# Online-softmax bookkeeping of the cross-attention: row bias and rescale factor moved from the vector engine to the scalar engine

A Trainium2 kernel in raw Bass, reviewed for correctness before it was run.

## The reference

~~~python
import numpy as np
import jax
import jax.numpy as jnp
def _softmax(x, axis=-1):
    return jax.nn.softmax(x, axis=axis)
def _gelu(x):
    return jax.nn.gelu(x, approximate=True)
def _silu(x):
    return jax.nn.silu(x)
def _sigmoid(x):
    return jax.nn.sigmoid(x)
def _layernorm(x, axis=-1, eps=1e-05):
    m = jnp.mean(x, axis=axis, keepdims=True)
    v = jnp.var(x, axis=axis, keepdims=True)
    return (x - m) / jnp.sqrt(v + eps)
def _scatter_add(tgt, idx, src, axis=0):
    return tgt.at[idx].add(src)
def _segment_sum(src, seg, n):
    return jax.ops.segment_sum(src, seg, n)
kernel_name = 'mk_perceiver_d1_seqx_r2_c2c347'
def setup_inputs(seed: int=0):
    np.random.seed(seed)
    _w = jnp.asarray
    def _rec_inputs():
        import jax
        import jax.numpy as jnp
        _rk = jax.random.key(seed)
        x = 7.22e-05 + 1 * jax.random.normal(jax.random.fold_in(_rk, 1), (8, 128, 512), jnp.float32)
        _lenS = 128 - jax.random.randint(jax.random.fold_in(_rk, 7), (8,), 0, max(1, 128 // 4) + 1, jnp.int32)
        _lenS2 = 2048 - jax.random.randint(jax.random.fold_in(_rk, 8), (8,), 0, max(1, 2048 // 4) + 1, jnp.int32)
        _ctx_768P = jax.random.normal(jax.random.fold_in(_rk, 11), (8, 16, 384), jnp.float32)
        _ctx_768c = jax.random.dirichlet(jax.random.fold_in(_rk, 511), 0.3 * jnp.ones((16,), jnp.float32), (8, 2048))
        _ctx_768t = jnp.einsum('bsk,bkd->bsd', _ctx_768c, _ctx_768P)
        _ctx_768t = _ctx_768t * jax.lax.rsqrt(jnp.mean(jnp.square(_ctx_768t)) + 1e-12) * 0.953939
        ctx_768 = -0.000191848 + 0.999787 * (_ctx_768t + 0.3 * jax.random.normal(jax.random.fold_in(_rk, 611), (8, 2048, 384), jnp.float32))
        return (x, ctx_768)
    x, ctx_768 = _rec_inputs()
    def _L0_xattn_setup():
        import jax, jax.numpy as jnp
        import numpy as np
        HEADS = 8
        DIM_HEAD = 64
        SCALE = DIM_HEAD ** (-0.5)
        key = jax.random.key(seed)
        ks = jax.random.split(key, 7)
        B, Nq, Nc = (4, 1024, 1024)
        Dq, Dc = (512, 384)
        inner = HEADS * DIM_HEAD
        x = jax.random.normal(ks[0], (B, Nq, Dq), dtype=jnp.float32)
        context = jax.random.normal(ks[1], (B, Nc, Dc), dtype=jnp.float32)
        Wq = jax.random.normal(ks[2], (Dq, inner), dtype=jnp.float32) * Dq ** (-0.5)
        Wk = jax.random.normal(ks[3], (Dc, inner), dtype=jnp.float32) * Dc ** (-0.5)
        Wv = jax.random.normal(ks[4], (Dc, inner), dtype=jnp.float32) * Dc ** (-0.5)
        Wo = jax.random.normal(ks[5], (inner, Dq), dtype=jnp.float32) * inner ** (-0.5)
        bo = jax.random.normal(ks[6], (Dq,), dtype=jnp.float32) * 0.01
        return {'x': x, 'context': context, 'Wq': Wq, 'Wk': Wk, 'Wv': Wv, 'Wo': Wo, 'bo': bo}
    _L0_xattn_all = _L0_xattn_setup()
    _L0_xattn_in = {k: v for k, v in _L0_xattn_all.items() if k in ('Wq', 'Wk', 'Wv', 'Wo', 'bo')}
    del _L0_xattn_all
    def _L0_attn_setup():
        import jax, jax.numpy as jnp
        import numpy as np
        B, T, D = (8, 1024, 512)
        K_SIZE = 512
        key = jax.random.key(seed)
        ks = jax.random.split(key, 4)
        s = 0.02
        return {'minibatch': jax.random.normal(ks[0], (B, T, D), dtype=jnp.float32), 'Wq': jax.random.normal(ks[1], (D, K_SIZE), dtype=jnp.float32) * s, 'bq': jnp.zeros((K_SIZE,), dtype=jnp.float32), 'Wk': jax.random.normal(ks[2], (D, K_SIZE), dtype=jnp.float32) * s, 'bk': jnp.zeros((K_SIZE,), dtype=jnp.float32), 'Wv': jax.random.normal(ks[3], (D, D), dtype=jnp.float32) * s, 'bv': jnp.zeros((D,), dtype=jnp.float32)}
    _L0_attn_all = _L0_attn_setup()
    _L0_attn_in = {k: v for k, v in _L0_attn_all.items() if k in ('Wq', 'bq', 'Wk', 'bk', 'Wv', 'bv')}
    del _L0_attn_all
    def _L0_ffn_setup():
        import jax, jax.numpy as jnp
        import numpy as np
        EXP_W, MAN_W = (4, 3)
        EXP_MAC, MAN_MAC = (5, 10)
        B, S, D = (8, 1024, 512)
        H = 4 * D
        def float_quantize(x, exp, man):
            bias = 2 ** (exp - 1) - 1
            min_exp = 1 - bias
            max_val = (2.0 - 2.0 ** (-man)) * 2.0 ** bias
            ax = jnp.abs(x)
            e = jnp.floor(jnp.log2(jnp.where(ax > 0, ax, 1.0)))
            e = jnp.maximum(e, float(min_exp))
            scale = jnp.exp2(e - man)
            q = jnp.round(x / scale) * scale
            q = jnp.where(jnp.abs(q) > max_val, jnp.sign(x) * jnp.inf, q)
            return jnp.where(ax == 0, x, q)
        key = jax.random.key(seed)
        k = jax.random.split(key, 5)
        return {'x': jax.random.normal(k[0], (B, S, D), dtype=jnp.float32), 'w1': jax.random.normal(k[1], (H, D), dtype=jnp.float32) * 0.02, 'b1': jax.random.normal(k[2], (H,), dtype=jnp.float32) * 0.02, 'w2': jax.random.normal(k[3], (D, H), dtype=jnp.float32) * 0.02, 'b2': jax.random.normal(k[4], (D,), dtype=jnp.float32) * 0.02}
    _L0_ffn_all = _L0_ffn_setup()
    _L0_ffn_in = {k: v for k, v in _L0_ffn_all.items() if k in ('w1', 'b1', 'w2', 'b2')}
    del _L0_ffn_all
    return {'x': x, 'ctx_768': ctx_768, 'L0_xattn_Wq': _L0_xattn_in['Wq'], 'L0_xattn_Wk': _L0_xattn_in['Wk'], 'L0_xattn_Wv': _L0_xattn_in['Wv'], 'L0_xattn_Wo': _L0_xattn_in['Wo'], 'L0_xattn_bo': _L0_xattn_in['bo'], 'L0_attn_Wq': _L0_attn_in['Wq'], 'L0_attn_bq': _L0_attn_in['bq'], 'L0_attn_Wk': _L0_attn_in['Wk'], 'L0_attn_bk': _L0_attn_in['bk'], 'L0_attn_Wv': _L0_attn_in['Wv'], 'L0_attn_bv': _L0_attn_in['bv'], 'L0_ffn_w1': _L0_ffn_in['w1'], 'L0_ffn_b1': _L0_ffn_in['b1'], 'L0_ffn_w2': _L0_ffn_in['w2'], 'L0_ffn_b2': _L0_ffn_in['b2']}
def reference(x, ctx_768, L0_xattn_Wq, L0_xattn_Wk, L0_xattn_Wv, L0_xattn_Wo, L0_xattn_bo, L0_attn_Wq, L0_attn_bq, L0_attn_Wk, L0_attn_bk, L0_attn_Wv, L0_attn_bv, L0_ffn_w1, L0_ffn_b1, L0_ffn_w2, L0_ffn_b2):
    import jax
    import jax.numpy as jnp
    def _L0_xattn_ref(x, context, Wq, Wk, Wv, Wo, bo):
        import jax, jax.numpy as jnp
        import numpy as np
        HEADS = 8
        DIM_HEAD = 64
        SCALE = DIM_HEAD ** (-0.5)
        B, Nq, _ = x.shape
        q = (x @ Wq).reshape(B, Nq, HEADS, DIM_HEAD)
        k = (context @ Wk).reshape(B, context.shape[1], HEADS, DIM_HEAD)
        v = (context @ Wv).reshape(B, context.shape[1], HEADS, DIM_HEAD)
        sim = jnp.einsum('bihd,bjhd->bhij', q, k) * SCALE
        attn = jax.nn.softmax(sim, axis=-1)
        out = jnp.einsum('bhij,bjhd->bihd', attn, v)
        out = out.reshape(B, Nq, HEADS * DIM_HEAD)
        return out @ Wo + bo
    def _L0_attn_ref(minibatch, Wq, bq, Wk, bk, Wv, bv):
        import jax, jax.numpy as jnp
        import numpy as np
        B, T, D = (8, 1024, 512)
        K_SIZE = 512
        queries = minibatch @ Wq + bq
        keys = minibatch @ Wk + bk
        values = minibatch @ Wv + bv
        logits = jnp.einsum('bik,bjk->bij', queries, keys)
        t = logits.shape[1]
        causal = jnp.triu(jnp.ones((t, t), dtype=bool), k=1)
        logits = jnp.where(causal[None, :, :], -jnp.inf, logits)
        sqrt_k = jnp.sqrt(jnp.asarray(Wq.shape[1], dtype=logits.dtype))
        probs = jax.nn.softmax(logits, axis=1) / sqrt_k
        read = jnp.einsum('bij,bjv->biv', probs, values)
        return minibatch + read
    def _L0_ffn_ref(x, w1, b1, w2, b2):
        import jax, jax.numpy as jnp
        import numpy as np
        EXP_W, MAN_W = (4, 3)
        EXP_MAC, MAN_MAC = (5, 10)
        B, S, D = (8, 1024, 512)
        H = 4 * D
        def float_quantize(x, exp, man):
            bias = 2 ** (exp - 1) - 1
            min_exp = 1 - bias
            max_val = (2.0 - 2.0 ** (-man)) * 2.0 ** bias
            ax = jnp.abs(x)
            e = jnp.floor(jnp.log2(jnp.where(ax > 0, ax, 1.0)))
            e = jnp.maximum(e, float(min_exp))
            scale = jnp.exp2(e - man)
            q = jnp.round(x / scale) * scale
            q = jnp.where(jnp.abs(q) > max_val, jnp.sign(x) * jnp.inf, q)
            return jnp.where(ax == 0, x, q)
        h = jax.nn.relu(jnp.einsum('bsd,hd->bsh', x, w1) + b1)
        hq = float_quantize(h, EXP_W, MAN_W)
        wq = float_quantize(w2, EXP_W, MAN_W)
        bq = float_quantize(b2, EXP_MAC, MAN_MAC)
        out = jnp.einsum('bsh,dh->bsd', hq, wq) + bq
        out = float_quantize(out, EXP_MAC, MAN_MAC)
        return out
    x = x + _L0_xattn_ref(_layernorm(x, axis=-1), ctx_768, L0_xattn_Wq, L0_xattn_Wk, L0_xattn_Wv, L0_xattn_Wo, L0_xattn_bo)
    x = x + _L0_attn_ref(_layernorm(x, axis=-1), L0_attn_Wq, L0_attn_bq, L0_attn_Wk, L0_attn_bk, L0_attn_Wv, L0_attn_bv)
    x = x + _L0_ffn_ref(_layernorm(x, axis=-1), L0_ffn_w1, L0_ffn_b1, L0_ffn_w2, L0_ffn_b2)
    return x
_drawn_inputs = setup_inputs
def setup_inputs(seed=0):
    import zlib
    import numpy as np
    out = dict(_drawn_inputs(seed))
    spreads = {'L0_attn_bq': (0.0, 0.8), 'L0_attn_bk': (0.0, 0.8), 'L0_attn_bv': (0.0, 0.8)}
    factors = {'L0_xattn_bo': 6.099,
     'L0_attn_Wq': 5.632,
     'L0_attn_Wk': 6.059,
     'L0_attn_Wv': 5.144,
     'L0_ffn_b1': 8.0,
     'L0_ffn_b2': 6.262}
    for name, (base, spread) in spreads.items():
        noise = np.random.default_rng([zlib.crc32(name.encode()), seed]).standard_normal(out[name].shape)
        drawn = base * np.exp(spread * noise) if base else spread * noise
        out[name] = jnp.asarray(drawn.astype(out[name].dtype))
    for name, factor in factors.items():
        out[name] = (out[name] * factor).astype(out[name].dtype)
    return out
~~~

## The kernel before

This version passed the check below.

Parts that the change does not touch are left out, as marked.

~~~python
import concourse.bass as bass
from concourse import mybir
from contextlib import ExitStack
F32 = mybir.dt.float32
F16 = mybir.dt.float16
BF16 = mybir.dt.bfloat16
F8 = mybir.dt.float8e4
ALU = mybir.AluOpType
ACT = mybir.ActivationFunctionType
AX = mybir.AxisListType.X
P = 128
B, T, D = 8, 128, 512
S, DC = 2048, 384
HEADS, DH = 8, 64
PAIRS = HEADS // 2
QUARTERS = 4
QW = S // QUARTERS
JT = QW // P
NJ = S // P
CC = DC // P
DCH = D // P
H = 4 * D
HC = H // P
VW = 2 * DH + 2
W_SCALE = 16.0
W1_SCALE = 32.0
EXP_SCALE = DH ** -0.5 / (W_SCALE * W_SCALE)
SHIFT = 4.0
EPS = 1e-5
MASKED = -3.0e38
SLOTS = B * PAIRS * QUARTERS
STAGES = B * PAIRS
F_RING, H_RING, L_RING, T_RING = 2, 3, 2, 3
DRAIN = 7
EARLY_CTX = 6
BLOCKS = HC // 4
def place(nc, base, spec):
    out = {}
    for name, shape, dt in spec:
        size = mybir.dt.size(dt)
        for n in shape[1:]:
            size *= n
        out[name] = nc.alloc_sbuf_tensor_at(name, shape, dt, offset=base)
        base += (size + 31) // 32 * 32
    return out, base
def perceiver_kernel(nc, x, ctx_t, xwq, xwk, xwv, xwo, xbo, awq, abq, awk, abk, awv, abv,
                     w1_t, b1, w2_t, b2, out):
    base0 = (nc.sbuf_base + 63) // 64 * 64
    keep, q_base = place(nc, base0, [
        ("o_all", [P, B, D], F32),
        ("ident", [P, P], F32), ("causal", [P, P], F32),
        ("bo_row", [P, D], F32), ("bv_row", [P, D], F32), ("b2_row", [P, D], F32),
        ("bq_col", [P, DCH], F32), ("bk_col", [P, DCH], F32), ("b1_col", [P, HC, 1], F32),
        ("b2_half", [P, D], F16),
        ("stats", [P, B, 6], F32), ("mean_var", [P, B, 2], F32), ("rstd", [P, B], F32), ("exponent", [P, B], F32),
        ("q_max", [P, 2, 1], F32), ("floor", [P, 2, 2, 1], F32), ("bias", [P, 2, 2, 1], F32), ("step", [P, 2, 2, 1], F32),
        ("fade", [P, 4, 2, 1], F32), ("acc", [P, 2, VW], F32), ("o_rec", [P, 2, 1], F32), ("o_sum", [P, 2, DH], F32),
    ])
    queries, ctx0_base = place(nc, q_base, [("q_h", [P, PAIRS, B * T], F16), ("q_l", [P, PAIRS, B * T], F16)])
    even, ctx1_base = place(nc, ctx0_base, [
        ("ctx_h0", [P, QUARTERS, CC, QW], F16), ("ctx_l0", [P, QUARTERS, CC, QW], F16)])
    odd, p_base = place(nc, ctx1_base, [
        ("ctx_h1", [P, QUARTERS, CC, QW], F16), ("ctx_l1", [P, QUARTERS, CC, QW], F16)])
    probs, raw_base = place(nc, p_base, [
        ("p_f", [P, F_RING, 2, QW], F32), ("p_h", [P, H_RING, 2, QW], F16), ("p_l", [P, L_RING, 2, QW], F16),
        ("pt_h", [P, T_RING, 2 * JT, T], F16), ("pt_l", [P, T_RING, 2 * JT, T], F16)])
    w_base = nc.sbuf_usable_end // 64 * 64 - 4 * CC * D * 2 - 4 * S * 2 - 2 * NJ * 4 * VW * 2
    staging, _ = place(nc, raw_base, [("raw", [P, 2, CC, QW], F32)])
    weights, k_base = place(nc, w_base, [
        ("wk_h", [P, CC, D], F16), ("wk_l", [P, CC, D], F16), ("wv_h", [P, CC, D], F16), ("wv_l", [P, CC, D], F16)])
    keys, v_base = place(nc, k_base, [("k_h", [P, 2, S], F16), ("k_l", [P, 2, S], F16)])
    values, end = place(nc, v_base, [("v0", [P, NJ, 4, VW], F16), ("v1", [P, NJ, 4, VW], F16)])
    assert end <= nc.sbuf_usable_end
    early_base = v_base + NJ * 4 * VW * 2
    early, early_end = place(nc, early_base, [("wv_raw", [P, CC, D], F32), ("wk_raw", [P, CC, D], F32)])
    assert early_end <= end
    first, first_end = place(nc, ctx1_base, [
        ("x_in", [P, B, D], F32), ("xt_h", [P, DCH, B * T], F16), ("xt_l", [P, DCH, B * T], F16),
        ("wq_raw", [P, DCH, D], F32), ("wq_h", [P, DCH, D], F16), ("wq_l", [P, DCH, D], F16),
    ])
    assert first_end <= raw_base
    late_w, late_w_end = place(nc, ctx0_base, [
        ("wo_h", [P, DCH, D], F16), ("wo_l", [P, DCH, D], F16), ("aq_h", [P, DCH, D], F16), ("aq_l", [P, DCH, D], F16),
        ("ak_h", [P, DCH, D], F16), ("ak_l", [P, DCH, D], F16)])
    assert late_w_end <= ctx1_base
    out_turned, ot_end = place(nc, ctx1_base, [("ot_h", [P, DCH, B * T], F16), ("ot_l", [P, DCH, B * T], F16)])
    assert ot_end <= p_base
    turned, at_end = place(nc, q_base, [("at_h", [P, DCH, B * T], F16), ("at_l", [P, DCH, B * T], F16)])
    assert at_end <= ctx0_base
    attn, attn_end = place(nc, p_base, [
        ("v2", [P, B, D], F32),
        ("logit", [P, 2, T], F32), ("prob", [P, 2, T], F32), ("probn", [P, 2, T], F32),
        ("nmax", [P, B], F32), ("psum_row", [P, B], F32), ("prec", [P, B], F32)])
    assert attn_end <= raw_base
    resid, av_base = place(nc, raw_base, [("xr", [P, B, D], F32)])
    late_v, av_end = place(nc, av_base, [("av_h", [P, DCH, D], F16), ("av_l", [P, DCH, D], F16)])
    assert av_end <= w_base, (av_end, w_base)
    qk, qk_end = place(nc, v_base, [("q2", [P, DCH, B * T], F32), ("k2", [P, DCH, B * T], F32)])
    assert qk_end <= end
    ffn1, ffn1_end = place(nc, w_base, [("w1_h", [P, 4, DCH, P], F16), ("w1_l", [P, 4, DCH, P], F16)])
    assert ffn1_end <= k_base
    ffn_in, ffn_in_end = place(nc, k_base, [
        ("w1_raw", [P, 4, DCH, P], F32), ("w2_raw", [P, 2, D], F32), ("w2_8", [P, 2, D], F8),
        ("h_8", [P, 2, D], F8), ("y16", [P, 2, D], F16)])
    assert ffn_in_end <= v_base
    hidden, _ = place(nc, v_base, [("hq", [P, HC, B, T], BF16)])
    ffn2, ffn2_end = place(nc, ctx0_base, [("w2_b", [P, HC, D], BF16)])
    assert ffn2_end <= ctx1_base
    (o_all, ident, causal, bo_row, bv_row, b2_row, bq_col, bk_col, b1_col, b2_half, stats, mean_var, rstd, exponent,
     q_max, floor, bias, step, fade, acc, o_rec, o_sum) = keep.values()
    q_h, q_l = queries.values()
    ctx_h, ctx_l = [even["ctx_h0"], odd["ctx_h1"]], [even["ctx_l0"], odd["ctx_l1"]]
    p_f, p_h, p_l, pt_h, pt_l = probs.values()
    raw = staging["raw"]
    wk_h, wk_l, wv_h, wv_l = weights.values()
    k_h, k_l = keys.values()
    v = [values["v0"], values["v1"]]
    wv_raw, wk_raw = early.values()
    x_in, xt_h, xt_l, wq_raw, wq_h, wq_l = first.values()
    w_h = [late_w["wo_h"], late_w["aq_h"], late_w["ak_h"], late_v["av_h"]]
    w_l = [late_w["wo_l"], late_w["aq_l"], late_w["ak_l"], late_v["av_l"]]
    w_dram = [xwo, awq, awk, awv]
    ot_h, ot_l = out_turned.values()
    at_h, at_l = turned.values()
    v2, logit, prob, probn, nmax, psum_row, prec = attn.values()
    xr = resid["xr"]
    q2, k2 = qk.values()
    w1_h, w1_l = ffn1.values()
    w1_raw, w2_raw, w2_8, h_8, y16 = ffn_in.values()
    hq, w2_b = hidden["hq"], ffn2["w2_b"]
    head_rows = [slice(0, DH), slice(DH, P)]
    with ExitStack() as ctx:
        def psum(name, shape):
            return ctx.enter_context(nc.psum_tensor(name, shape, F32))
        def sem(name):
            return ctx.enter_context(nc.semaphore(name))
        v_ps, k_ps = psum("v_ps", [P, 512]), psum("k_ps", [P, 512])
        e_ps = [psum("e_ps0", [P, 2, 512]), psum("e_ps1", [P, 2, 512])]
        o_ps = [psum("o_ps0", [P, 512]), psum("o_ps1", [P, 512])]
# ... lines 140 to 150 left out
        wv_hi = sem("wv_hi")
        wv_split = sem("wv_split")
        wk_hi = sem("wk_hi")
        wk_split = sem("wk_split")
        norm_step = sem("norm_step")
        rstd_ready = sem("rstd_ready")
        eps_added = sem("eps_added")
        var_ready = sem("var_ready")
        xn_ready = sem("xn_ready")
        xt_filled = sem("xt_filled")
        xt_hi = sem("xt_hi")
        xt_split = sem("xt_split")
        q_filled = sem("q_filled")
        q_hi = sem("q_hi")
        q_split = sem("q_split")
        raw_landed = [sem(f"raw_landed{i}") for i in range(2)]
        ctx_hi = sem("ctx_hi")
        ctx_split = sem("ctx_split")
        v_ones = sem("v_ones")
        v_filled = sem("v_filled")
        v_hi = sem("v_hi")
        v_split = sem("v_split")
        k_filled = sem("k_filled")
        k_hi = sem("k_hi")
        k_split = sem("k_split")
        e_filled = sem("e_filled")
        e_maxed = sem("e_maxed")
        floor_ready = sem("floor_ready")
        bias_ready = sem("bias_ready")
        step_ready = sem("step_ready")
        fade_ready = sem("fade_ready")
        p_hi = sem("p_hi")
        p_full = sem("p_full")
        p_split = sem("p_split")
        pt_h_landed = [sem(f"pt_h_landed{i}") for i in range(T_RING)]
        pt_l_landed = [sem(f"pt_l_landed{i}") for i in range(T_RING)]
        pv_done = sem("pv_done")
        acc_ready = sem("acc_ready")
        o_rec_ready = sem("o_rec_ready")
        o_sum_ready = sem("o_sum_ready")
        o_ready = sem("o_ready")
        wx_landed = [sem(f"wx_landed{i}") for i in range(2 * CC)]
        wx_hi = sem("wx_hi")
        wx_split = sem("wx_split")
        xr_landed = [sem(f"xr_landed{r}") for r in range(B)]
        tr_filled = sem("tr_filled")
        tr_hi = sem("tr_hi")
        tr_split = sem("tr_split")
        xb_ready = sem("xb_ready")
        acc_filled = sem("acc_filled")
        x1_ready = sem("x1_ready")
        ln_step = sem("ln_step")
        xn2_ready = sem("xn2_ready")
        x1n_ready = sem("x1n_ready")
        mm2_filled = sem("mm2_filled")
        mm2_copied_a = sem("mm2_copied_a")
        mm2_copied_v = sem("mm2_copied_v")
        logit_filled = sem("logit_filled")
        logit_masked = sem("logit_masked")
# ... lines 210 to 231 left out
        E_LAG, X_LAG, PV_LAG = 1, 2, 5
        def stage_of(s):
            return s // QUARTERS, s % QUARTERS
        def pair_of(n):
            return n // PAIRS, n % PAIRS
# ... lines 237 to 252 left out
        def _(sp):
# ... lines 254 to 257 left out
            def load_ctx(i):
                if i >= 2:
                    sp.wait_ge(ctx_split, i - 1)
                b, q = i // QUARTERS, i % QUARTERS
                sp.dma_start(raw[:, i % 2, :, :], ctx_t[b, q].rearrange("c p n -> p c n")).then_inc(raw_landed[i % 2], 16)
            load_ctx(0)
# ... lines 264 to 304 left out
        def _(pe):
            def three_passes(acc, lefts, rights, n):
                (lh, ll), (rh, rl) = lefts, rights
                todo = [(lh, rh, c) for c in range(n)] + [(ll, rh, c) for c in range(n)] + [(lh, rl, c) for c in range(n)]
                for i, (a, m, c) in enumerate(todo):
                    mm = pe.matmul(acc, a(c), m(c), start=(i == 0), stop=(i == len(todo) - 1))
                return mm
            def value_tiles(s):
                b, g, j0 = v_tiles_of(s)
                pe.wait_ge(ctx_split, QUARTERS * b + j0 // JT + 1)
                if s:
                    pe.wait_ge(v_split, s)
# ... lines 317 to 325 left out
            def key_quarter(s):
                n, q = stage_of(s)
                b, p = pair_of(n)
                pe.wait_ge(ctx_split, QUARTERS * b + q + 1)
                if s:
                    pe.wait_ge(k_split, s)
# ... lines 332 to 347 left out
            def weighted_values(s):
# ... lines 349 to 353 left out
                pe.wait_ge(pt_l_landed[s % T_RING], landed)
                pe.wait_ge(v_split, QUARTERS * (PAIRS * b + 2 * g + q // 2) + (4 * q + 3) % 8 // 2 + 1)
                if s >= 2:
                    pe.wait_ge(acc_ready, s - 1)
# ... lines 358 to 455 left out
            def project(i):
# ... lines 457 to 461 left out
                else:
                    copied_a, copied_v = 8 * ((i - 4) // 12) + min((i - 4) % 12 + 1, 8), 4 * ((i - 4) // 12) + (i - 4) % 12 - 7
                    if (i - 4) % 12 < 8:
                        pe.wait_ge(mm2_copied_a, copied_a)
                    else:
                        pe.wait_ge(mm2_copied_v, copied_v)
                acc = t_bank[i % 4]
                if what < 2:
                    cols, rows = slice(t * P, t * P + P), slice(half * 512, half * 512 + 512)
                    mm = three_passes(acc, (lambda c: w_h[1 + what][:, c, cols], lambda c: w_l[1 + what][:, c, cols]),
                                      (lambda c: at_h[:, c, rows], lambda c: at_l[:, c, rows]), DCH)
                else:
                    rows = slice((4 * half + t) * P, (4 * half + t) * P + P)
                    mm = three_passes(acc, (lambda c: at_h[:, c, rows], lambda c: at_l[:, c, rows]),
                                      (lambda c: w_h[3][:, c, :], lambda c: w_l[3][:, c, :]), DCH)
                mm.then_inc(mm2_filled, 1)
# ... lines 478 to 567 left out
        def _(act):
            for r in range(4, B):
                act.dma_start(x_in[:, r, :], x[r]).then_inc(x_landed[r], 16)
            def wq_high(c):
                act.wait_ge(wq_landed, 16)
                act.activation(wq_h[:, c, :], wq_raw[:, c, :], ACT.Copy, scale=W_SCALE).then_inc(wq_hi, 1)
            def wv_high():
                act.wait_ge(wv_landed, 16)
                act.activation(wv_h[:, :, :], wv_raw[:, :, :], ACT.Copy, scale=W_SCALE).then_inc(wv_hi, 1)
            def wk_high():
                act.wait_ge(wk_landed, 16)
                act.activation(wk_h[:, :, :], wk_raw[:, :, :], ACT.Copy, scale=W_SCALE).then_inc(wk_hi, 1)
            def turned_high_x(r):
                act.wait_ge(xt_filled, r + 1)
                act.activation(xt_h[:, :, r * P:r * P + P], t_bank[r % 4].rearrange("p (c n) -> p c n", c=DCH),
                               ACT.Copy).then_inc(xt_hi, 1)
            def q_high(i):
                half, p = i // 4, i % 4
                act.wait_ge(q_filled, i + 1)
                act.activation(q_h[:, p, half * 512:half * 512 + 512], kv_bank[i % 2][:, :], ACT.Copy).then_inc(q_hi, 1)
            def ctx_high(i):
                b, q = i // QUARTERS, i % QUARTERS
                act.wait_ge(raw_landed[i % 2], 16 * (i // 2) + 16)
                if b >= 2:
                    act.wait_ge(v_filled, 16 * (b - 1))
                    act.wait_ge(k_filled, 16 * (b - 1))
                elif b == 1:
                    act.wait_ge(q_filled, 8)
                act.activation(ctx_h[b % 2][:, q, :, :], raw[:, i % 2, :, :], ACT.Copy).then_inc(ctx_hi, 1)
            def v_high(s):
                b, g, j0 = v_tiles_of(s)
                act.wait_ge(v_filled, s + 1)
                if b and s % 8 == 0:
                    act.wait_ge(pv_done, 16 * (b - 1) + 8 * g + 8)
                if s == 8:
                    act.wait_ge(v_ones, 4)
                act.activation(v[g][:, j0:j0 + 2, :, 0:DH], v_ps[:, :].rearrange("p (j h d) -> p j h d", j=2, d=DH),
                               ACT.Copy).then_inc(v_hi, 1)
            def k_high(s):
                n, q = stage_of(s)
                act.wait_ge(k_filled, s + 1)
                if n >= 2:
                    act.wait_ge(e_filled, s - 7)
                act.activation(k_h[:, n % 2, q * QW:q * QW + QW], k_ps[:, :], ACT.Copy).then_inc(k_hi, 1)
            def fade_of(s):
                act.wait_ge(step_ready, s // QUARTERS * 3 + s % QUARTERS)
                if s >= QUARTERS:
                    act.wait_ge(acc_ready, s - 3)
                act.activation(fade[:, s % 4, :, :], step[:, s % 2, :, :], ACT.Exp, scale=EXP_SCALE).then_inc(fade_ready, 1)
            def exps(s, h):
                act.wait_ge(bias_ready, s + 1)
                if s >= H_RING:
                    act.wait_ge(pt_h_landed[(s - H_RING) % T_RING], 16 * ((s - H_RING) // T_RING) + 16)
                if s >= F_RING:
                    act.wait_ge(p_split, s - F_RING + 1)
                act.activation(p_h[:, s % H_RING, h, :], e_ps[s % 2][:, h, :], ACT.Exp, scale=EXP_SCALE,
                               bias=bias[:, s % 2, h, :]).then_inc(p_hi, 1)
                act.activation(p_f[:, s % F_RING, h, :], e_ps[s % 2][:, h, :], ACT.Exp, scale=EXP_SCALE,
                               bias=bias[:, s % 2, h, :]).then_inc(p_full, 1)
            wq_high(0)
            wq_high(1)
            turned_high_x(0)
            turned_high_x(1)
            wq_high(2)
            wq_high(3)
            turned_high_x(2)
            turned_high_x(3)
            wv_high()
            q_high(0)
            ctx_high(0)
            q_high(1)
            q_high(2)
            for r in range(4, B):
                turned_high_x(r)
            wk_high()
            q_high(3)
            ctx_high(1)
            for i in range(4, 8):
                q_high(i)
            def load_ctx(i):
                act.wait_ge(ctx_split, i - 1)
                b, q = i // QUARTERS, i % QUARTERS
                act.dma_start(raw[:, i % 2, :, :], ctx_t[b, q].rearrange("c p n -> p c n")).then_inc(raw_landed[i % 2], 16)
            def load_weight(i):
                k = weight_slot(i)
                if i < 2 * CC:
                    act.wait_ge(ctx_split, B * QUARTERS - 1 + k // CC)
                else:
                    act.wait_ge(wx_split, i - 2 * CC + 1)
                act.dma_start(raw[:, k // CC, k % CC, :], w_dram[i // 4][(i % 4) * P:(i % 4 + 1) * P, :])\
                    .then_inc(wx_landed[k], 16)
            def steady(s):
                x = s - X_LAG
                if s < SLOTS:
                    v_high(s)
                if 0 <= x < SLOTS:
                    if x % QUARTERS:
                        fade_of(x)
                    exps(x, 0)
                if s < SLOTS:
                    k_high(s)
                if 0 <= x < SLOTS:
                    exps(x, 1)
            for s in range(SLOTS):
                n, q = stage_of(s)
                steady(s)
                if s < 2:
                    ctx_high(s + 2)
                if q == 1 and QUARTERS + n < B * QUARTERS:
                    ctx_high(QUARTERS + n)
                if q == 3 and EARLY_CTX + n < B * QUARTERS:
                    load_ctx(EARLY_CTX + n)
                if s == SLOTS - 17:
                    for i in range(2 * CC):
                        load_weight(i)
                if 2 * CC <= s - SLOTS + 20 < 16:
                    load_weight(s - SLOTS + 20)
            def turned_high(what, r):
                act.wait_ge(tr_filled, turn_at(what, r) + 1)
                dst = ot_h if what == 0 else at_h
                act.activation(dst[:, :, r * P:r * P + P], turn_bank(what, r)[:, :].rearrange("p (c n) -> p c n", c=DCH),
                               ACT.Copy).then_inc(tr_hi, 1)
            def q_or_k(i):
                half, what, t = i // 12, i % 12 // 4, i % 4
                act.wait_ge(mm2_filled, i + 1)
                dst, col = ((q2, bq_col), (k2, bk_col))[what]
                act.activation(dst[:, t, half * 512:half * 512 + 512], t_bank[i % 4], ACT.Identity,
                               bias=col[:, t:t + 1], scale=1.0 / W_SCALE).then_inc(mm2_copied_a, 1)
            def prob_exp(b):
                act.wait_ge(nmax_ready, b + 1)
                if b >= 2:
                    act.wait_ge(probn_ready, b - 1)
                act.activation(prob[:, b % 2, :], logit[:, b % 2, :], ACT.Exp, bias=nmax[:, b:b + 1],
                               accum_out=psum_row[:, b:b + 1]).then_inc(prob_ready, 1)
            def hidden_round(block, j):
                m = 8 * block + j
                act.wait_ge(h_filled, m + 1)
                if m >= 2:
                    act.wait_ge(h_ready, m - 1)
                act.activation(h_8[:, j % 2, :], t_bank[j % 4], ACT.Relu, bias=b1_col[:, 4 * block + j % 4, :],
                               scale=1.0 / W1_SCALE, saturate=False).then_inc(h_q8, 1)
            act.wait_ge(wx_split, 16)
            for r in range(B):
# ... lines 711 to 743 left out
        def _(dve):
# ... lines 745 to 751 left out
            def row_norm(rows):
                dve.wait_ge(rstd_ready, x_groups.index(rows) + 1)
                for r in rows:
                    dve.tensor_scalar(x_in[:, r, :], x_in[:, r, :], mean_var[:, r, 0:1], rstd[:, r:r + 1],
                                      ALU.subtract, ALU.mult).then_inc(xn_ready, 1)
            def wq_low(c):
                dve.wait_ge(wq_hi, c + 1)
                dve.scalar_tensor_tensor(wq_l[:, c, :], wq_raw[:, c, :], W_SCALE, wq_h[:, c, :],
                                         ALU.mult, ALU.subtract).then_inc(wq_split, 1)
            def wv_low():
                dve.wait_ge(wv_hi, 1)
                dve.scalar_tensor_tensor(wv_l[:, :, :], wv_raw[:, :, :], W_SCALE, wv_h[:, :, :],
                                         ALU.mult, ALU.subtract).then_inc(wv_split, 1)
            def wk_low():
                dve.wait_ge(wk_hi, 1)
                dve.scalar_tensor_tensor(wk_l[:, :, :], wk_raw[:, :, :], W_SCALE, wk_h[:, :, :],
                                         ALU.mult, ALU.subtract).then_inc(wk_split, 1)
            def turned_low_x(r):
                dve.wait_ge(xt_hi, r + 1)
                rows = slice(r * P, r * P + P)
                dve.tensor_tensor(xt_l[:, :, rows], t_bank[r % 4].rearrange("p (c n) -> p c n", c=DCH),
                                  xt_h[:, :, rows], ALU.subtract).then_inc(xt_split, 1)
            def q_low(i):
                half, p = i // 4, i % 4
                cols = slice(half * 512, half * 512 + 512)
                dve.wait_ge(q_hi, i + 1)
                dve.tensor_tensor(q_l[:, p, cols], kv_bank[i % 2][:, :], q_h[:, p, cols], ALU.subtract).then_inc(q_split, 1)
            def v_low(s):
                b, g, j0 = v_tiles_of(s)
                dve.wait_ge(v_hi, s + 1)
                dve.tensor_tensor(v[g][:, j0:j0 + 2, :, DH + 1:2 * DH + 1],
                                  v_ps[:, :].rearrange("p (j h d) -> p j h d", j=2, d=DH),
                                  v[g][:, j0:j0 + 2, :, 0:DH], ALU.subtract).then_inc(v_split, 1)
            def k_low(s):
                n, q = stage_of(s)
                cols = slice(q * QW, q * QW + QW)
                dve.wait_ge(k_hi, s + 1)
                dve.tensor_tensor(k_l[:, n % 2, cols], k_ps[:, :], k_h[:, n % 2, cols], ALU.subtract).then_inc(k_split, 1)
            def running_maximum(s):
                q = s % QUARTERS
                dve.wait_ge(e_filled, s + 1)
                if q == 0:
                    dve.tensor_reduce(floor[:, s % 2, :, :], e_ps[s % 2][:, :, :], AX, ALU.max, negate=True)\
                        .then_inc(floor_ready, 1)
                else:
                    dve.tensor_reduce(q_max[:, :, :], e_ps[s % 2][:, :, :], AX, ALU.max, negate=True).then_inc(e_maxed, 1)
                    dve.wait_ge(e_maxed, s // QUARTERS * 3 + q)
                    dve.tensor_tensor(floor[:, s % 2, :, :], q_max[:, :, :], floor[:, (s - 1) % 2, :, :], ALU.min)\
                        .then_inc(floor_ready, 1)
                dve.wait_ge(floor_ready, s + 1)
                dve.tensor_scalar(bias[:, s % 2, :, :], floor[:, s % 2, :, :], EXP_SCALE, SHIFT, ALU.mult, ALU.add)\
                    .then_inc(bias_ready, 1)
                if q:
                    dve.tensor_tensor(step[:, s % 2, :, :], floor[:, s % 2, :, :], floor[:, (s - 1) % 2, :, :], ALU.subtract)\
                        .then_inc(step_ready, 1)
            def accumulate(s):
                q = s % QUARTERS
                dve.wait_ge(pv_done, s + 1)
                if q == 0:
                    ins = dve.tensor_copy(acc[:, :, :], o_ps[s % 2][:, 0:2 * VW].rearrange("p (h d) -> p h d", h=2))
                else:
                    dve.wait_ge(fade_ready, s // QUARTERS * 3 + q)
                    dve.wait_ge(acc_ready, s)
                    for h in range(2):
                        ins = dve.scalar_tensor_tensor(acc[:, h, :], acc[:, h, :], fade[:, s % 4, h, :],
                                                       o_ps[s % 2][:, h * VW:h * VW + VW], ALU.mult, ALU.add)
                ins.then_inc(acc_ready, 1)
            def o_norm(n):
                b, p = pair_of(n)
                dve.wait_ge(acc_ready, 4 * n + 4)
                dve.reciprocal(o_rec[:, :, :], acc[:, :, DH:DH + 1]).then_inc(o_rec_ready, 1)
                dve.tensor_tensor(o_sum[:, :, :], acc[:, :, 0:DH], acc[:, :, DH + 1:2 * DH + 1], ALU.add)\
                    .then_inc(o_sum_ready, 1)
                dve.wait_ge(o_rec_ready, n + 1)
                dve.wait_ge(o_sum_ready, n + 1)
                dve.tensor_tensor(o_all[:, b, p * P:p * P + P].rearrange("p (h d) -> p h d", h=2), o_sum[:, :, :],
                                  o_rec[:, :, :].broadcast_to([P, 2, DH]), ALU.mult).then_inc(o_ready, 1)
            def split_weight(i):
                k = weight_slot(i)
                hi, lo = w_h[i // 4][:, i % 4, :], w_l[i // 4][:, i % 4, :]
                src = raw[:, k // CC, k % CC, :]
                dve.wait_ge(wx_landed[k], 16 * (i // (2 * CC)) + 16)
                dve.tensor_scalar(hi, src, W_SCALE, None, ALU.mult).then_inc(wx_hi, 1)
                dve.wait_ge(wx_hi, i + 1)
                dve.scalar_tensor_tensor(lo, src, W_SCALE, hi, ALU.mult, ALU.subtract).then_inc(wx_split, 1)
            row_stats(x_groups[0])
            row_stats(x_groups[1])
# ... lines 839 to 859 left out
            def steady(s):
# ... lines 861 to 865 left out
                if s < SLOTS:
                    v_low(s)
                if 0 <= done < SLOTS and done % QUARTERS == 3:
                    o_norm(done // QUARTERS)
                if s < SLOTS:
                    k_low(s)
# ... lines 872 to 875 left out
            def turned_low(what, r):
# ... lines 877 to 880 left out
                dve.tensor_tensor(lo[:, :, rows], turn_bank(what, r)[:, :].rearrange("p (c n) -> p c n", c=DCH),
                                  hi[:, :, rows], ALU.subtract).then_inc(tr_split, 1)
            def row_moments(i):
                r = i % B
# ... lines 885 to 887 left out
            def norm(i):
                r = i % B
                dve.wait_ge(rstd_ready, len(x_groups) + i + 1)
                dve.tensor_scalar(o_all[:, r, :], xr[:, r, :], mean_var[:, r, 0:1], rstd[:, r:r + 1],
                                  ALU.subtract, ALU.mult).then_inc(xn2_ready, 1)
            def residual(r):
                dve.wait_ge(acc_filled, r + 1)
                dve.wait_ge(xb_ready, r + 1)
                dve.scalar_tensor_tensor(xr[:, r, :], out_bank(r), 1.0 / (W_SCALE * W_SCALE), xr[:, r, :],
                                         ALU.mult, ALU.add).then_inc(x1_ready, 1)
                dve.wait_ge(x1_ready, r + 1)
                row_moments(r)
            def v_rows(i):
                half, t = i // 12, i % 4
                dve.wait_ge(mm2_filled, i + 1)
                dve.scalar_tensor_tensor(v2[:, 4 * half + t, :], t_bank[i % 4], 1.0 / W_SCALE, bv_row[:, :],
                                         ALU.mult, ALU.add).then_inc(mm2_copied_v, 1)
            def mask_logits(b):
                dve.wait_ge(logit_filled, b + 1)
                if b >= 2:
                    dve.wait_ge(prob_ready, b - 1)
                dve.tensor_tensor(logit[:, b % 2, :], kv_bank[0][:, 0:T], causal[:, :], ALU.add).then_inc(logit_masked, 1)
                dve.wait_ge(logit_masked, b + 1)
                dve.tensor_reduce(nmax[:, b:b + 1], logit[:, b % 2, :], AX, ALU.max, negate=True).then_inc(nmax_ready, 1)
            def prob_norm(b):
# ... lines 913 to 917 left out
                dve.tensor_scalar(probn[:, b % 2, :], prob[:, b % 2, :], prec[:, b:b + 1], D ** -0.5,
                                  ALU.mult, ALU.mult).then_inc(probn_ready, 1)
            def add_read(b):
                dve.wait_ge(read_filled, b + 1)
                dve.wait_ge(x1n_ready, b + 1)
                dve.tensor_tensor(xr[:, b, :], r_bank[b % 2][:, :], xr[:, b, :], ALU.add).then_inc(x2_ready, 1)
                dve.wait_ge(x2_ready, b + 1)
                row_moments(B + b)
            def w1_high(block, j):
                dve.wait_ge(w1_raw_landed[j], 16 * block + 16)
                if block:
                    dve.wait_ge(h_filled, 8 * block - 3 + j)
                dve.tensor_scalar(w1_h[:, j, :, :], w1_raw[:, j, :, :], W1_SCALE, None, ALU.mult).then_inc(w1_hi, 1)
                dve.wait_ge(w1_hi, 4 * block + j + 1)
                dve.scalar_tensor_tensor(w1_l[:, j, :, :], w1_raw[:, j, :, :], W1_SCALE, w1_h[:, j, :, :],
                                         ALU.mult, ALU.subtract).then_inc(w1_split, 1)
            def w2_round(block, j):
                i = 4 * block + j
# ... lines 936 to 1005 left out
            for r in range(B):
                dve.wait_ge(y_filled, r + 1)
                dve.tensor_tensor(y16[:, r % 2, :], r_bank[r % 2][:, :], b2_row[:, :], ALU.add).then_inc(y_q16, 1)
                dve.wait_ge(y_q16, r + 1)
                dve.tensor_tensor(xr[:, r, :], xr[:, r, :], y16[:, r % 2, :], ALU.add).then_inc(y_ready, 1)
        @block.gpsimd
        def _(pool):
# ... lines 1013 to 1022 left out
            def inverse_root(var, root, power, i):
                pool.tensor_scalar(root, var, EPS, None, ALU.add).then_inc(eps_added, 1)
                pool.wait_ge(eps_added, i + 1)
                pool.tensor_tensor(root, root, power, ALU.pow).then_inc(rstd_ready, 1)
# ... lines 1027 to 1030 left out
            def ctx_low(i):
                b, q = i // QUARTERS, i % QUARTERS
                pool.wait_ge(ctx_hi, i + 1)
                pool.tensor_tensor(ctx_l[b % 2][:, q, :, :], raw[:, i % 2, :, :], ctx_h[b % 2][:, q, :, :],
                                   ALU.subtract).then_inc(ctx_split, 1)
            def p_low(s):
                pool.wait_ge(p_full, 2 * s + 2)
# ... lines 1038 to 1040 left out
                pool.tensor_tensor(p_l[:, s % L_RING, :, :], p_f[:, s % F_RING, :, :], p_h[:, s % H_RING, :, :],
                                   ALU.subtract).then_inc(p_split, 1)
            for rows in x_groups:
                x_inverse_deviation(rows)
# ... lines 1045 to 1050 left out
            for s in range(SLOTS):
# ... lines 1052 to 1054 left out
                if s < 2:
                    ctx_low(s + 2)
                if q == 1 and QUARTERS + n < B * QUARTERS:
                    ctx_low(QUARTERS + n)
            def add_bias(r):
                pool.wait_ge(xr_landed[r], 16)
                pool.tensor_tensor(xr[:, r, :], xr[:, r, :], bo_row[:, :], ALU.add).then_inc(xb_ready, 1)
            def inverse_deviation(i):
                r = i % B
                pool.wait_ge(var_ready, i + 1)
                inverse_root(mean_var[:, r, 1:2], rstd[:, r:r + 1], exponent[:, 0:1], len(x_groups) + i)
            def add_norm(r):
                pool.wait_ge(xn2_ready, r + 1)
                pool.tensor_tensor(xr[:, r, :], xr[:, r, :], o_all[:, r, :], ALU.add).then_inc(x1n_ready, 1)
            pool.wait_ge(small_landed, 96)
            for s in range(SLOTS, SLOTS + 6):
# ... lines 1071 to 1084 left out
def kernel(**inputs):
# ... lines 1086 to 1090 left out
    arrays = {
        "x": a["x"],
        "ctx_t": np.ascontiguousarray(a["ctx_768"].reshape(B, QUARTERS, QW, CC, P).transpose(0, 1, 3, 4, 2)),
        "xwq": a["L0_xattn_Wq"], "xwk": a["L0_xattn_Wk"], "xwv": a["L0_xattn_Wv"], "xwo": a["L0_xattn_Wo"],
        "xbo": a["L0_xattn_bo"],
# ... lines 1096 to 1103 left out
    for name, t in arrays.items():
        feed[f"in_{name}"] = np.ascontiguousarray(t)
        args.append(nc.dram_tensor(f"in_{name}", t.shape, mybir.dt.from_np(t.dtype), kind="ExternalInput").ap())
    args.append(nc.dram_tensor("out_0", (B, T, D), F32, kind="ExternalOutput").ap())
# ... lines 1108 to 1111 left out
~~~

## The change

The change takes work off the vector engine in the cross-attention loop. The vector engine now only keeps the running negated row maximum in `floor`, while the scalar engine turns it into the exponent bias with an Identity activation (`row_bias`). The rescale factor `fade` comes from two consecutive biases as exp(bias_s − bias_(s−1)), so the `step` buffer and the `step_ready` semaphore are dropped. `fade_of` moves behind the two `exps` calls so that the probabilities come first.

~~~diff
--- before.py
+++ after.py
@@ -52,9 +52,9 @@
         ("bo_row", [P, D], F32), ("bv_row", [P, D], F32), ("b2_row", [P, D], F32),
         ("bq_col", [P, DCH], F32), ("bk_col", [P, DCH], F32), ("b1_col", [P, HC, 1], F32),
         ("b2_half", [P, D], F16),
         ("stats", [P, B, 6], F32), ("mean_var", [P, B, 2], F32), ("rstd", [P, B], F32), ("exponent", [P, B], F32),
-        ("q_max", [P, 2, 1], F32), ("floor", [P, 2, 2, 1], F32), ("bias", [P, 2, 2, 1], F32), ("step", [P, 2, 2, 1], F32),
+        ("q_max", [P, 2, 1], F32), ("floor", [P, 2, 2, 1], F32), ("bias", [P, 2, 2, 1], F32),
         ("fade", [P, 4, 2, 1], F32), ("acc", [P, 2, VW], F32), ("o_rec", [P, 2, 1], F32), ("o_sum", [P, 2, DH], F32),
     ])
     queries, ctx0_base = place(nc, q_base, [("q_h", [P, PAIRS, B * T], F16), ("q_l", [P, PAIRS, B * T], F16)])
     even, ctx1_base = place(nc, ctx0_base, [
@@ -106,9 +106,9 @@
     hidden, _ = place(nc, v_base, [("hq", [P, HC, B, T], BF16)])
     ffn2, ffn2_end = place(nc, ctx0_base, [("w2_b", [P, HC, D], BF16)])
     assert ffn2_end <= ctx1_base
     (o_all, ident, causal, bo_row, bv_row, b2_row, bq_col, bk_col, b1_col, b2_half, stats, mean_var, rstd, exponent,
-     q_max, floor, bias, step, fade, acc, o_rec, o_sum) = keep.values()
+     q_max, floor, bias, fade, acc, o_rec, o_sum) = keep.values()
     q_h, q_l = queries.values()
     ctx_h, ctx_l = [even["ctx_h0"], odd["ctx_h1"]], [even["ctx_l0"], odd["ctx_l1"]]
     p_f, p_h, p_l, pt_h, pt_l = probs.values()
     raw = staging["raw"]
@@ -176,9 +176,8 @@
         e_filled = sem("e_filled")
         e_maxed = sem("e_maxed")
         floor_ready = sem("floor_ready")
         bias_ready = sem("bias_ready")
-        step_ready = sem("step_ready")
         fade_ready = sem("fade_ready")
         p_hi = sem("p_hi")
         p_full = sem("p_full")
         p_split = sem("p_split")
@@ -608,13 +607,20 @@
                 act.wait_ge(k_filled, s + 1)
                 if n >= 2:
                     act.wait_ge(e_filled, s - 7)
                 act.activation(k_h[:, n % 2, q * QW:q * QW + QW], k_ps[:, :], ACT.Copy).then_inc(k_hi, 1)
+            def row_bias(s):
+                act.wait_ge(floor_ready, s + 1)
+                act.activation(bias[:, s % 2, :, :], floor[:, s % 2, :, :], ACT.Identity, scale=EXP_SCALE, bias=SHIFT)\
+                    .then_inc(bias_ready, 1)
             def fade_of(s):
-                act.wait_ge(step_ready, s // QUARTERS * 3 + s % QUARTERS)
+                act.wait_ge(bias_ready, s + 1)
                 if s >= QUARTERS:
                     act.wait_ge(acc_ready, s - 3)
-                act.activation(fade[:, s % 4, :, :], step[:, s % 2, :, :], ACT.Exp, scale=EXP_SCALE).then_inc(fade_ready, 1)
+                for h in range(2):
+                    ins = act.activation(fade[:, s % 4, h, :], bias[:, (s - 1) % 2, h, :], ACT.Exp, scale=-1.0,
+                                         bias=bias[:, s % 2, h, :])
+                ins.then_inc(fade_ready, 1)
             def exps(s, h):
                 act.wait_ge(bias_ready, s + 1)
                 if s >= H_RING:
                     act.wait_ge(pt_h_landed[(s - H_RING) % T_RING], 16 * ((s - H_RING) // T_RING) + 16)
@@ -657,18 +663,20 @@
                 act.dma_start(raw[:, k // CC, k % CC, :], w_dram[i // 4][(i % 4) * P:(i % 4 + 1) * P, :])\
                     .then_inc(wx_landed[k], 16)
             def steady(s):
                 x = s - X_LAG
+                if 0 <= x < SLOTS:
+                    row_bias(x)
                 if s < SLOTS:
                     v_high(s)
                 if 0 <= x < SLOTS:
-                    if x % QUARTERS:
-                        fade_of(x)
                     exps(x, 0)
                 if s < SLOTS:
                     k_high(s)
                 if 0 <= x < SLOTS:
                     exps(x, 1)
+                    if x % QUARTERS:
+                        fade_of(x)
             for s in range(SLOTS):
                 n, q = stage_of(s)
                 steady(s)
                 if s < 2:
@@ -795,16 +803,11 @@
                         .then_inc(floor_ready, 1)
                 else:
                     dve.tensor_reduce(q_max[:, :, :], e_ps[s % 2][:, :, :], AX, ALU.max, negate=True).then_inc(e_maxed, 1)
                     dve.wait_ge(e_maxed, s // QUARTERS * 3 + q)
-                    dve.tensor_tensor(floor[:, s % 2, :, :], q_max[:, :, :], floor[:, (s - 1) % 2, :, :], ALU.min)\
-                        .then_inc(floor_ready, 1)
-                dve.wait_ge(floor_ready, s + 1)
-                dve.tensor_scalar(bias[:, s % 2, :, :], floor[:, s % 2, :, :], EXP_SCALE, SHIFT, ALU.mult, ALU.add)\
-                    .then_inc(bias_ready, 1)
-                if q:
-                    dve.tensor_tensor(step[:, s % 2, :, :], floor[:, s % 2, :, :], floor[:, (s - 1) % 2, :, :], ALU.subtract)\
-                        .then_inc(step_ready, 1)
+                    for h in range(2):
+                        ins = dve.tensor_scalar(floor[:, s % 2, h, :], q_max[:, h, :], floor[:, (s - 1) % 2, h, :], None, ALU.min)
+                    ins.then_inc(floor_ready, 1)
             def accumulate(s):
                 q = s % QUARTERS
                 dve.wait_ge(pv_done, s + 1)
                 if q == 0:
~~~

## The check

The check is the build for the chip, then a run in the instruction-level simulator with its race detector on. The run must end, and the outputs must be finite and agree with the reference within bounds. The ways it can end:

A. it passes
B. a data race: two accesses to the same memory (SBUF, PSUM or DRAM) that nothing orders, a PSUM bank conflict among them
C. a semaphore race: a wait that different increments can meet, or an increment or clear that is not ordered with a wait and can change what the wait sees
D. deadlock or hang: instructions wait on each other for ever, whether the build finds the cycle, the simulator stops, or the run times out
E. NaN or inf turns up in an output or on the way
F. wrong values: finite, but they differ from the reference by more than the check allows
G. a read of memory that was never written or still holds another tile's data, or an access out of bounds
H. the build refuses the kernel: no space, an operand or instruction that the hardware rules do not allow, or a check of the builder such as low-precision accumulation
I. the chip stops the program with an error

## The review, before the run

**`bias`, least trusted.** It has two slots, and the scalar engine is now its only writer and reader.
- RAW: `exps` and `fade_of` both execute `act.wait_ge(bias_ready, s + 1)`, which also covers the older bias s−1.
- WAR against `exps(s-2)`: its `p_full` must release `e_ps[s % 2]` to PE before energies s. Those lead to `e_filled`, then `floor_ready`, then `row_bias(s)`. This is ordered, assuming the elided PE code protects that bank, as it had to before.
- WAR against `fade_of(s-1)`: it reads `bias[:, (s - 2) % 2]`, the slot that `row_bias(s)` overwrites. `floor_ready` for s depends only on `exps(s-2)` and older work, so no semaphore closes this pair. Only scalar-engine program order does. The Trainium skill's PSUM page describes the ScalarE queue as strict FIFO. The earlier instruction therefore likely streams in its operand before the later one writes. Every explicit self-wait visible in the kernel guards a read after write, so this should hold unless the detector also wants a semaphore for same-engine WAR.

**`floor`, two slots.** DVE writes it; DVE and now ACT read it.
- ACT RAW: `act.wait_ge(floor_ready, s + 1)`. The increment sits on the second of the two `tensor_scalar` calls, the same last-instruction pattern that `accumulate` already uses.
- DVE RAW on slot s−1: the old self-wait on `floor_ready` is gone. However, `dve.wait_ge(e_maxed, ...)` waits for a reduction issued after the previous floor write, so in-order completion covers it.
- ACT read of floor s−2 against the DVE write of floor s: `row_bias(s-2)`, then `exps(s-2)`, `p_full`, PE energies s, `e_filled`, DVE. Ordered.
- At q = 0 the reduction overwrites a slot that the previous `tensor_scalar` read. With `running_maximum` in the elided lines ahead of `v_low`, the `v_hi` that `v_low` then waits for is issued after `row_bias` has waited on that read's `floor_ready`.

**`q_max`.** Its RAW is guarded by `e_maxed`. Its reuse is covered by the same `v_hi` path, and for the last slot by the `tr_hi` that `turned_low` waits on.

**`e_ps`.** PE must not overwrite it before the DVE reduction ends. `p_full` comes after `row_bias`, which waited on `floor_ready`, so the reduction is finished. ACT reads the bank only after the DVE reduction, so no bank conflict is added.

**`fade`, four slots.** `act.wait_ge(acc_ready, s - 3)` still protects the slot that `accumulate(s-4)` read. The second activation carries `fade_ready`, giving one increment per slot with q ≠ 0. That matches the consumer's `s // QUARTERS * 3 + q`.

**Counts.** `floor_ready` and `bias_ready` each get 128 increments, one per slot, from one engine each. `e_maxed` still reaches 3 per stage. No visible user of `step_ready` remains.

**Deadlock.** `row_bias(s-2)` now precedes `v_high(s)`. It needs energies s−2 and the DVE maximum s−2. Those need `k_low(s-2)` and `exps(s-4)`, both fed by earlier ACT trips. At s = 2, `row_bias(0)` needs only energies 0, and `ctx_high(2)` to `ctx_high(4)` are already issued. The later `fade_of(s)` runs in ACT trip s+2 while `accumulate(s)` runs in DVE trip s+6. No cycle found.

**Layout.** `step` is 16 bytes padded to 32, so the buffers after it move down 32 bytes. They stay 32-byte aligned, as the skill's DMA page requires for transposes. `w_base` is computed from the end and does not move.

**Operands.** `tensor_scalar` with a [P, 1] fp32 pointer, `None` and one op follows existing forms. `bias=SHIFT` is the first nonzero float bias given to an activation here. The skill's ScalarE page allows immediate scale and bias, but if the builder takes float biases only from prepared constants, it would refuse 4.0. This is the second doubt.

**Uninitialised reads.** `fade_of` runs only when q ≥ 1, so bias s−1 always exists.

**Numerics.** bias_s − bias_(s−1) equals EXP_SCALE·(floor_s − floor_(s−1)) up to rounding, because SHIFT cancels. It is at most about zero, so the exponential cannot overflow. It also uses the very biases that the probabilities used.

A 62%, B 15%, C 2%, D 3%, E 1%, F 2%, G 1%, H 13%, I 1%.

Forecast: A.

## The result

The version failed with a data race.

~~~text
RaceCondition: Single-core race (core 0)
WRITE(bias_65) without proper synchronization with prior op READ(bias_65) which is Activation instruction #50, but this WRITE is only synchronized with Activation instructions through #47.
Prior Instruction I-9954 : ACT Activation wait:S[bias_ready]>=2 out=[dt.float32@fade_66_set+2:[[8, 128], [1, 1]]] in=[dt.float32@bias_65_set:[[4, 128], [1, 1]], dt.float32@bias_65_set+2:[[4, 128], [1, 1]], -1, 0] func=ActivationFunctionType.Exp 
Current Instruction I-9959 : ACT Activation wait:S[floor_ready]>=3 out=[dt.float32@bias_65_set:[[4, 128], [1, 2]]] in=[dt.float32@floor_64_set:[[4, 128], [1, 2]], 4, 0.00048828125, 0] func=ActivationFunctionType.Identity  update:S[bias_ready]++1
~~~

## The repair

A later version passed the same check. Against the failing version:

~~~diff
--- before.py
+++ after.py
@@ -47,19 +47,19 @@
                      w1_t, b1, w2_t, b2, out):
     base0 = (nc.sbuf_base + 63) // 64 * 64
     keep, q_base = place(nc, base0, [
         ("o_all", [P, B, D], F32),
         ("ident", [P, P], F32), ("causal", [P, P], F32),
         ("bo_row", [P, D], F32), ("bv_row", [P, D], F32), ("b2_row", [P, D], F32),
         ("bq_col", [P, DCH], F32), ("bk_col", [P, DCH], F32), ("b1_col", [P, HC, 1], F32),
         ("b2_half", [P, D], F16),
         ("stats", [P, B, 6], F32), ("mean_var", [P, B, 2], F32), ("rstd", [P, B], F32), ("exponent", [P, B], F32),
-        ("q_max", [P, 2, 1], F32), ("floor", [P, 2, 2, 1], F32), ("bias", [P, 2, 2, 1], F32),
+        ("q_max", [P, 2, 1], F32), ("floor", [P, 2, 2, 1], F32), ("bias", [P, 8, 2, 1], F32),
         ("fade", [P, 4, 2, 1], F32), ("acc", [P, 2, VW], F32), ("o_rec", [P, 2, 1], F32), ("o_sum", [P, 2, DH], F32),
     ])
     queries, ctx0_base = place(nc, q_base, [("q_h", [P, PAIRS, B * T], F16), ("q_l", [P, PAIRS, B * T], F16)])
     even, ctx1_base = place(nc, ctx0_base, [
         ("ctx_h0", [P, QUARTERS, CC, QW], F16), ("ctx_l0", [P, QUARTERS, CC, QW], F16)])
     odd, p_base = place(nc, ctx1_base, [
         ("ctx_h1", [P, QUARTERS, CC, QW], F16), ("ctx_l1", [P, QUARTERS, CC, QW], F16)])
     probs, raw_base = place(nc, p_base, [
         ("p_f", [P, F_RING, 2, QW], F32), ("p_h", [P, H_RING, 2, QW], F16), ("p_l", [P, L_RING, 2, QW], F16),
@@ -604,38 +604,38 @@
                                ACT.Copy).then_inc(v_hi, 1)
             def k_high(s):
                 n, q = stage_of(s)
                 act.wait_ge(k_filled, s + 1)
                 if n >= 2:
                     act.wait_ge(e_filled, s - 7)
                 act.activation(k_h[:, n % 2, q * QW:q * QW + QW], k_ps[:, :], ACT.Copy).then_inc(k_hi, 1)
             def row_bias(s):
                 act.wait_ge(floor_ready, s + 1)
-                act.activation(bias[:, s % 2, :, :], floor[:, s % 2, :, :], ACT.Identity, scale=EXP_SCALE, bias=SHIFT)\
+                act.activation(bias[:, s % 8, :, :], floor[:, s % 2, :, :], ACT.Identity, scale=EXP_SCALE, bias=SHIFT)\
                     .then_inc(bias_ready, 1)
             def fade_of(s):
                 act.wait_ge(bias_ready, s + 1)
                 if s >= QUARTERS:
                     act.wait_ge(acc_ready, s - 3)
                 for h in range(2):
-                    ins = act.activation(fade[:, s % 4, h, :], bias[:, (s - 1) % 2, h, :], ACT.Exp, scale=-1.0,
-                                         bias=bias[:, s % 2, h, :])
+                    ins = act.activation(fade[:, s % 4, h, :], bias[:, (s - 1) % 8, h, :], ACT.Exp, scale=-1.0,
+                                         bias=bias[:, s % 8, h, :])
                 ins.then_inc(fade_ready, 1)
             def exps(s, h):
                 act.wait_ge(bias_ready, s + 1)
                 if s >= H_RING:
                     act.wait_ge(pt_h_landed[(s - H_RING) % T_RING], 16 * ((s - H_RING) // T_RING) + 16)
                 if s >= F_RING:
                     act.wait_ge(p_split, s - F_RING + 1)
                 act.activation(p_h[:, s % H_RING, h, :], e_ps[s % 2][:, h, :], ACT.Exp, scale=EXP_SCALE,
-                               bias=bias[:, s % 2, h, :]).then_inc(p_hi, 1)
+                               bias=bias[:, s % 8, h, :]).then_inc(p_hi, 1)
                 act.activation(p_f[:, s % F_RING, h, :], e_ps[s % 2][:, h, :], ACT.Exp, scale=EXP_SCALE,
-                               bias=bias[:, s % 2, h, :]).then_inc(p_full, 1)
+                               bias=bias[:, s % 8, h, :]).then_inc(p_full, 1)
             wq_high(0)
             wq_high(1)
             turned_high_x(0)
             turned_high_x(1)
             wq_high(2)
             wq_high(3)
             turned_high_x(2)
             turned_high_x(3)
             wv_high()
~~~

## Which parts matter

Each of these was run through the same check:

- the repair without its part at lines 630 to 632 (from `bias=bias[:, s % 2, h, :]).then_inc(p_hi, 1)`) of the failing version: passed the check
- only the part of the repair at lines 613 to 613 (from `act.activation(bias[:, s % 2, :, :], floor[:, s % 2, :, :], ACT.Identi`) of the failing version: was refused by the build ("IndexError: index 2 for dimension 1 is out of range [0, 2) for [128, 2, 2, 1]. Note bass does not support negative indexing. /   line 566, in perceiver_kernel: @block.scalar /   line 681, in _: steady(s)")
- only the part of the repair at lines 620 to 621 (from `ins = act.activation(fade[:, s % 4, h, :], bias[:, (s - 1) % 2, h, :],`) of the failing version: was refused by the build ("IndexError: index 2 for dimension 1 is out of range [0, 2) for [128, 2, 2, 1]. Note bass does not support negative indexing. /   line 566, in perceiver_kernel: @block.scalar /   line 681, in _: steady(s)")
- only the part of the repair at lines 630 to 632 (from `bias=bias[:, s % 2, h, :]).then_inc(p_hi, 1)`) of the failing version: was refused by the build ("IndexError: index 2 for dimension 1 is out of range [0, 2) for [128, 2, 2, 1]. Note bass does not support negative indexing. /   line 566, in perceiver_kernel: @block.scalar /   line 681, in _: steady(s)")
- the repair without its part at lines 56 to 56 (from `("q_max", [P, 2, 1], F32), ("floor", [P, 2, 2, 1], F32), ("bias", [P, `) of the failing version: was refused by the build ("IndexError: index 2 for dimension 1 is out of range [0, 2) for [128, 2, 2, 1]. Note bass does not support negative indexing. /   line 566, in perceiver_kernel: @block.scalar /   line 681, in _: steady(s)")
- the repair without its part at lines 613 to 613 (from `act.activation(bias[:, s % 2, :, :], floor[:, s % 2, :, :], ACT.Identi`) of the failing version: read memory that it had not written, or went out of bounds ("RuntimeError: Attempt to read data for sbuf tensor bias_65 (id: 22) accessed memory that's uninitialized")

## Why

**The fault.** `bias` has two slots, and after the change the scalar engine both writes and reads them. `row_bias(s)` writes `bias[:, s % 2, :, :]`. `fade_of(s-1)` reads two slots, its own `(s - 1) % 2` and the previous one, `(s - 2) % 2`. The second is the slot that `row_bias(s)` overwrites.

**The message fits s = 2.** The prior instruction waits for `bias_ready` >= 2, which is `act.wait_ge(bias_ready, s + 1)` with s = 1. It writes `fade` at offset 2 (slot 1, h = 0) and reads `bias` at offset 0 (slot 0) and offset 2 (slot 1). That is `fade_of(1)`, h = 0. The current instruction waits for `floor_ready` >= 3 and writes `bias` from offset 0, so it is `row_bias(2)`.

**Where the horizon lies.** With `X_LAG` = 2, `fade_of(1)` is the last activation work of ACT trip 3, and `row_bias(2)` opens trip 4. Counting back from `fade_of(1)`, h = 0, as #50: the two activations of `exps(1, 1)` are #49 and #48, and `k_high(3)` is #47. Each of these has at most one wait, so no separate wait instruction should intervene.

`row_bias(2)` is thus known to follow `k_high(3)`, and nothing that the detector counts orders it after `exps(1, 1)` or `fade_of(1)`. The DVE code that calls `running_maximum` is left out, but `k_low` waits on `k_hi`, which would give this horizon if `running_maximum(2)` runs after `k_low(3)`.

Two edits combine. `fade_of` now reads the previous slot, so a bias value lives one slot longer. It also moved behind `exps(x, 1)`, past `k_high`. In its old place, ahead of `exps(x, 0)`, `fade_of(1)` would come before `k_high(3)` and inside the horizon (not run).

**The repair.** `bias` grows to eight slots, and every `bias` index becomes `% 8`.
- `row_bias(2)` then writes slot 2, which nothing has read.
- When slot `s % 8` is reused, its last possible reader is `fade_of(s-7)` in ACT trip s−5.
- If the horizon is `k_high(s+1)`, or the last `k_high` once there are no more, that reader is long finished. That would be a real ordering through existing semaphores, not silence. By the same count three slots would do while `k_high` still runs, but the count does not cover `row_bias(127)`: the last one, `k_high(127)`, comes before `fade_of(125)`, which would read the reused slot (not run).

**Which parts matter.**
- The declaration is needed. Without it the build stops with the IndexError, as it does for each part tried alone without it.
- The `row_bias` part is needed. Without it only slots 0 and 1 are ever written, and a reader of slot 2 meets uninitialised memory.
- The `fade_of` part was not dropped in any run. By the code, `fade_of(7)` would still read slot 0 and `row_bias(8)` would still overwrite it, so the same race should return (not run).
- The `exps` part has nothing to do with the race: the repair without it passed. That does not make it dispensable. With `% 2` there, `exps(2, h)` uses the bias of slot 0, written by `row_bias(0)`, while `fade_of` uses the true biases. By the code each quarter's weight, except where s % 8 is 0 or 1, would be off by a factor of exp(stale bias − true bias). That run shows only that the outputs stayed within bounds.

The move of the bias computation to ACT, the `tensor_scalar` minimum, the dropped `floor_ready` self-wait and `bias=SHIFT` stay unchanged in the version that passes.

**Not settled.** Whether an ACT self-wait on `fade_ready` before `row_bias`, or only moving `fade_of` back, would also pass: neither was run.

## On a chip

Nothing shown demonstrates harm on a chip. Both instructions are on the scalar engine, and the strict-FIFO statement that the review cites suggests the small `bias` read is done before the later write. No measurement of a same-engine write after read is shown, so the checker's objection is certain and the damage is not.

## The review in hindsight

The review found the exact pair and put it first: `fade_of(s-1)` against `row_bias(s)`, with "no semaphore closes this pair". It then chose A.

The step that went wrong is "this should hold unless the detector also wants a semaphore for same-engine WAR". It assumed, without checking, that program order on one engine counts as order for the race detector.

Its support was "Every explicit self-wait visible in the kernel guards a read after write". That was incomplete. In the version before, the DVE's `dve.wait_ge(floor_ready, s + 1)` also put the read of `q_max` ahead of the next reduction that overwrites it. The main `bias`, `floor`, `e_ps` and `fade` reuse pairs were closed by a chain of waits, and this one was left to queue order. An unclosed pair, with B defined as accesses that nothing orders, deserved the larger chance.

Asking which later ACT instruction `floor_ready` does cover would have sharpened it. `fade_of` had just moved from before `k_high` to after it, and the review did not weigh that move for slot lifetime.

Its conclusions on `floor`, its counts and its deadlock argument agree with the passing repair, which keeps that code; its `v_hi` chain for `floor` and `q_max` rests on left-out lines and is not confirmed. Its `exps(s-2)` chain agrees with the message, since #47 comes after `exps(0, 1)`, but "depends only on `exps(s-2)` and older work" put the horizon too early. The second doubt, `bias=SHIFT`, was unfounded: the message shows the immediate 4 accepted.

## What to carry to other kernels

When a value's producer moves onto the engine that consumes it, recheck every slot reuse: this race detector asked for synchronization even between two instructions of one engine. Count ring slots from the last reader, including one that reads the previous slot, and place that reader against the last instruction the writer's wait is known to cover. Check every index of a resized ring by hand, because here a run that left the `exps` readers on the old modulus still passed.
